# A change to a kernel

A Trainium2 kernel in raw Bass. Each change is traced through the code before it is run; then its result is given, and at the end why.

## The inputs

The reference program's inputs, by name, type and shape:

~~~text
x: float32 [2, 1024, 256]
ctx_1024: float32 [2, 154, 256]
L0_xattn_Wq: float32 [256, 256]
L0_xattn_bq: float32 [256]
L0_xattn_Wk: float32 [256, 256]
L0_xattn_bk: float32 [256]
L0_xattn_Wv: float32 [256, 256]
L0_xattn_bv: float32 [256]
L0_xattn_Wo: float32 [256, 256]
L0_xattn_bo: float32 [256]
L0_ffn_wr: float32 [256, 8]
L0_ffn_br: float32 [8]
L0_ffn_w1: float32 [8, 256, 1024]
L0_ffn_b1: float32 [8, 1024]
L0_ffn_w2: float32 [8, 1024, 256]
L0_ffn_b2: float32 [8, 256]
L1_xattn_wq: float32 [256, 1024]
L1_xattn_wk: float32 [256, 1024]
L1_xattn_wv: float32 [256, 1024]
L1_xattn_wo: float32 [1024, 256]
L1_xattn_bo: float32 [256]
L1_xattn_w1: float32 [256, 1024]
L1_xattn_b1: float32 [1024]
L1_xattn_w2: float32 [1024, 256]
L1_xattn_b2: float32 [256]
L1_xattn_ln1_g: float32 [256]
L1_xattn_ln1_b: float32 [256]
L1_xattn_ln2_g: float32 [256]
L1_xattn_ln2_b: float32 [256]
L1_ffn_norm_weight: float32 [256]
L1_ffn_router_weight: float32 [16, 256]
L1_ffn_router_bias: float32 [16]
L1_ffn_fc1_weight: float32 [12, 1024, 256]
L1_ffn_fc1_bias: float32 [12, 1024]
L1_ffn_fc2_weight: float32 [12, 256, 1024]
L1_ffn_fc2_bias: float32 [12, 256]
L1_ffn_constant_vectors: float32 [2, 256]
~~~

## The kernel

This version passes the check below. Parts that the changes do not touch are left out, as marked.

~~~python
import math
from contextlib import ExitStack
import concourse.bass as bass
from concourse import mybir
F32 = mybir.dt.float32
I32 = mybir.dt.int32
U32 = mybir.dt.uint32
F32R = mybir.dt.float32r
PARTS = ("high", "low")
ACT = mybir.ActivationFunctionType
ALU = mybir.AluOpType
X_AXIS = mybir.AxisListType.X
# ... lines 13 to 15 left out
BATCH, SEQ, CTX = 2, 1024, 154
N = BATCH * SEQ
TILES = N // P
TPB = SEQ // P
# ... lines 20 to 22 left out
HALF_HEADS = P // HD0
# ... lines 24 to 26 left out
GW = GROUP * CTX
# ... lines 28 to 35 left out
FC = F // P
# ... lines 37 to 41 left out
INNER = H1 * HD1
# ... lines 43 to 68 left out
    def then(self, ins):
        ins.then_inc(self.sem, 1)
        self.done += 1
        self.eng.wait_ge(self.sem, self.ahead + self.done)
# ... lines 73 to 92 left out
def at_least(eng, sem, value):
    if not isinstance(value, int) or value > 0:
# ... lines 95 to 104 left out
        last = nc.vector.bn_aggr(k.mv[:, t, :], k.stats[:, t, :])
    own.then(last)
    nc.vector.tensor_scalar(k.rstd[:, :], k.mv[:, :, 1], EPS, None, ALU.add).then_inc(sums, 1)
def apply_normalisation(k, t):
    return k.nc.vector.tensor_scalar(k.XN[:, t, :], k.X[:, t, :], k.mv[:, t, 0:1],
# ... lines 110 to 114 left out
def context_stage(k):
    nc = k.nc
    with ExitStack() as own_memory:
# ... lines 118 to 125 left out
        kT_parts = [sb(f"kT_{part}", [P, BATCH, HALVES, CTX], F32R) for part in PARTS]
# ... lines 127 to 141 left out
        with nc.Block() as block:
            @block.sync
            def _(sp):
# ... lines 145 to 147 left out
                for q in range(4):
                    sp.dma_start(k.X[:, q * TILES // 4:(q + 1) * TILES // 4, :],
# ... lines 150 to 186 left out
            def _(pool):
# ... lines 188 to 197 left out
                for q in range(4):
                    pool.wait_ge(x_kept, q + 1)
                    x = k.X[:, q * TILES // 4:(q + 1) * TILES // 4, :]
# ... lines 201 to 230 left out
            def _(dve):
# ... lines 232 to 237 left out
                for q in range(4):
                    dve.wait_ge(x_in[q], 16)
                    for t in range(q * TILES // 4, (q + 1) * TILES // 4):
                        last = nc.vector.bn_stats(k.stats[:, t, :], k.X[:, t, :])
# ... lines 242 to 308 left out
def attention0_stage(k):
    nc = k.nc
    k.stage_begins()
    with ExitStack() as own_memory:
# ... lines 313 to 317 left out
        qT = [sb(f"qT_{part}", [P, HALVES, P], F32R) for part in PARTS]
# ... lines 319 to 341 left out
        with nc.Block() as block:
            @block.tensor
            def _(pe):
# ... lines 345 to 418 left out
                def b_before(t, b):
                    return 0 if isinstance(t, int) and t == TPB else b
# ... lines 421 to 425 left out
                with pe.Fori(2, TPB) as t:
                    tile(t, 0, True, True)
                tile(TPB, 1, True, True)
                with pe.Fori(TPB + 1, TILES - 1) as t:
# ... lines 430 to 436 left out
            def _(pool):
                def stage_in(t):
                    at_least(pool, x_turned, t)
                    nc.gpsimd.tensor_copy(xin[:, :], k.XN[:, t, :]).then_inc(x_in_ready, 1)
# ... lines 441 to 445 left out
            def _(act):
                def raise_scores(t, h):
                    for g in (2 * h, 2 * h + 1):
                        act.wait_ge(shifted, 4 * t + g + 1)
                        part = k.probs[:, h, (g % 2) * GW:(g % 2 + 1) * GW]
                        nc.scalar.activation(part, part, ACT.Exp, scale=HD0 ** -0.5).then_inc(raised, 1)
# ... lines 452 to 478 left out
            def _(dve):
# ... lines 480 to 511 left out
                def divide(t, h):
                    out = k.PS[:, BANK_V, 0:HALF_HEADS * VW].rearrange("p (h v) -> p h v", v=VW)
                    part = inv[:, h * HALF_HEADS:(h + 1) * HALF_HEADS].rearrange("p (h a) -> p h a", a=1)
                    dve.wait_ge(summed, 2 * t + h + 1)
                    own.then(nc.vector.reciprocal(part, out[:, :, HD0:VW]))
                    at_least(dve, o_turned, t)
                    nc.vector.tensor_tensor(O[:, h * HALF_HEADS:(h + 1) * HALF_HEADS, :], out[:, :, 0:HD0],
                                            part.to_broadcast((P, HALF_HEADS, HD0)),
                                            ALU.mult).then_inc(divided, 1)
                def add_x(t):
                    dve.wait_ge(o_made, t + 1)
                    nc.vector.tensor_tensor(k.X[:, t, :], M[:, 0:D], k.X[:, t, :], ALU.add)\
                        .then_inc(x_added, 1)
                    dve.wait_ge(x_added, t + 1)
                    nc.vector.bn_stats(k.stats[:, t, :], k.X[:, t, :])
# ... lines 527 to 551 left out
def experts_stage(k, layer, count, slots, made, expert_of):
    nc = k.nc
    w1, w2, b1, b2 = (k.ap[f"{layer}{w}"] for w in ("w1", "w2", "b1", "b2"))
    HB = W * FC // 512
    CPB = FC // HB
    BANK_X, BANK_Y = 4, 5
    with ExitStack() as own_memory:
# ... lines 559 to 566 left out
        xT = [sb(f"rowsT_{part}", [P, 2, KC, W], F32R) for part in PARTS]
        h = sb("h", [P, FC, W])
        hT = [sb(f"hT_{part}", [P, 2, FC, W], F32R) for part in PARTS]
        w1_sb, w2_sb = sb("w1_sb", [P, KC, F]), sb("w2_sb", [P, FC, D])
        w1_parts = [sb(f"w1_{part}", [P, 2, KC, F], F32R) for part in PARTS]
        w2_parts = [sb(f"w2_{part}", [P, 2, FC, D], F32R) for part in PARTS]
# ... lines 573 to 584 left out
        def after(i, back=0):
# ... lines 586 to 589 left out
        def tiles(eng, one):
# ... lines 591 to 604 left out
        with nc.Block() as block:
            @block.sync
            def _(sp):
                def load(i):
# ... lines 609 to 619 left out
                    sp.dma_start(w2_sb[:, :, :], w2[bass.ds(e, 1), :, :, :]
# ... lines 621 to 633 left out
                tiles(sp, tile)
                load_last_bias(place(count - 1))
            @block.tensor
            def _(pe):
# ... lines 638 to 659 left out
                def down(i):
# ... lines 661 to 664 left out
                    for n in range(BLOCKS):
                        for f in range(FC):
                            last = product(nc, k.PS[:, BANK_Y + r, n * D:(n + 1) * D],
                                           lambda a: hT[a][:, r, f, n * P:(n + 1) * P],
                                           lambda b: w2_parts[b][:, r, f, :], f == 0, f == FC - 1)
# ... lines 670 to 677 left out
                tiles(pe, tile)
                down(place(count - 1))
            @block.scalar
            def _(act):
# ... lines 682 to 686 left out
                def high_w2(i):
# ... lines 688 to 690 left out
                    nc.scalar.activation(w2_parts[0][:, r, :, :], w2_sb[:, :, :], ACT.Copy).then_inc(w2_high, 1)
# ... lines 692 to 698 left out
                def bend(i, first):
# ... lines 700 to 702 left out
                    for q in range(HB):
# ... lines 704 to 712 left out
                        part = slice(q * CPB, (q + 1) * CPB)
                        nc.scalar.activation(hT[0][:, r, part, :], h[:, part, :], ACT.Copy).then_inc(h_high, 1)
# ... lines 715 to 724 left out
                tiles(act, tile)
            @block.gpsimd
            def _(pool):
# ... lines 728 to 736 left out
                tiles(pool, lambda i, first, last: store(i))
# ... lines 738 to 740 left out
            def _(dve):
# ... lines 742 to 747 left out
                def low_w2(i):
                    r = i[1]
                    dve.wait_ge(w2_high, after(i))
                    low(w2_parts[1][:, r, :, :], w2_sb[:, :, :], w2_parts[0][:, r, :, :]).then_inc(w2_ready, 1)
# ... lines 752 to 758 left out
                def low_h(i):
                    r = i[1]
                    for q in range(HB):
                        part = slice(q * CPB, (q + 1) * CPB)
                        dve.wait_ge(h_high, HB * after(i, 1) + q + 1)
                        low(hT[1][:, r, part, :], h[:, part, :], hT[0][:, r, part, :]).then_inc(h_ready, 1)
# ... lines 765 to 786 left out
                tiles(dve, tile)
                keep_y(place(count - 1))
def router_tensor(k, pe, experts, weights, xn_ready, turned, hT, hT_ready, scored):
    nc = k.nc
    for t in range(TILES + 2):
        if t < TILES:
            pe.wait_ge(xn_ready, t + 1)
            at_least(pe, hT_ready, t - 2)
            for c in range(KC):
                last = nc.tensor.transpose(k.PS[:, ROUTER_BANKS[t % 3], c * P:(c + 1) * P],
                                           k.XN[:, t, c * P:(c + 1) * P], k.ident)
# ... lines 798 to 826 left out
def route0_stage(k):
    nc = k.nc
    with ExitStack() as own_memory:
# ... lines 830 to 861 left out
        with nc.Block() as block:
# ... lines 863 to 913 left out
            def _(act):
# ... lines 915 to 932 left out
                for n in range(BATCH * IC):
                    b, i = divmod(n, IC)
                    act.wait_ge(m_made, n + 1)
                    nc.scalar.activation(k.keyval1[:, b, i, :], k.PS[:, M_BANKS[n % 2], 0:D],
# ... lines 937 to 1024 left out
                unit_keys(2)
                for n in range(BATCH * IC):
                    if n == 2:
                        unit_keys(3)
                    dve.wait_ge(kvT_made, n + 1)
                    at_least(dve, m_made, n - 1)
                    nc.vector.tensor_tensor(kvT[:, n % 2, :], k.PS[:, PAIR_BANKS[n % 2], 0:P], k.small["pairmask"],
                                            ALU.mult).then_inc(kvT_ready, 1)
def attention1_stage(k):
    nc = k.nc
    k.stage_begins()
    with ExitStack() as own_memory:
        def sb(name, shape, dt=F32):
            return own_memory.enter_context(nc.sbuf_tensor(name, shape, dt))
        def sem(name):
            return k.stage_semaphore(name)
        wq, w1, w2 = sb("wq", [P, KC, INNER]), sb("w1", [P, KC, F]), sb("w2", [P, FC, D])
        squares = sb("squares", [P, D])
        router_rows = sb("router_rows", [P, D])
        x2 = sb("x2", [P, D])
        n_measured, x2_ready = sem("n_measured"), sem("x2_ready")
        n_stats, n_mean, n_root, n_root2 = (sb(n, [P, width]) for n, width in (
            ("n_stats", 6), ("n_mean", 2), ("n_root", 1), ("n_root2", 1)))
        rT = sb("rT", [P, KC, P])
        n_summed, n_rooted, n_once, n_squared, n_summed2, n_rooted2, n_ready = (sem(n) for n in (
            "n_summed", "n_rooted", "n_once", "n_squared", "n_summed2", "n_rooted2", "n_ready"))
        r_turned, rT_ready, l_made, l_ready = (sem(n) for n in ("r_turned", "rT_ready", "l_made", "l_ready"))
        wq_in, w1_in, w2_in = sem("wq_in"), sem("w1_in"), sem("w2_in")
        fixed_high, fixed_ready = sem("fixed_high"), sem("fixed_ready")
        xhT_made, xhT_high, qnT_high, h_high, h_ready = (sem(n) for n in (
            "xhT_made", "xhT_high", "qnT_high", "h_high", "h_ready"))
        mean2 = sb("mean2", [P, TILES, 2])
        rstd2 = sb("rstd2", [P, TILES])
        xh = sb("xh", [P, D])
        xhT = sb("xhT", [P, KC, P])
        xhT_parts, qnT, hT_parts, wq_parts, w2_parts, kv_parts = (
            [sb(f"{name}_{part}", shape, F32R) for part in PARTS] for name, shape in (
                ("xhT", [P, KC, P]), ("qnT", [P, IC, P]), ("hT1", [P, FC, P]), ("wq1", [P, KC, INNER]),
                ("mw2", [P, FC, D]), ("keyval1", [P, BATCH, IC, D])))
        sq = sb("sq1", [P, INNER])
        ss = sb("ss1", [P, H1])
        rn = sb("rn1", [P, H1])
        qn = sb("qn", [P, INNER])
        qb = sb("qb", [P, 2, D])
        x1 = sb("x1", [P, 1, D])
        st1 = sb("st1", [P, 6])
        mv1 = sb("mv1", [P, 2])
        rs1 = sb("rs1", [P, 1])
        xh1 = sb("xh1", [P, D])
        xh1T = sb("xh1T", [P, KC, P])
        hT = sb("hT1", [P, FC, P])
        QT = TILES // 4
        made_in = [sem(f"made_in{q}") for q in range(4)]
        dve_own, x_whole = sem("dve_own"), sem("x_whole")
        sums, powers, sums2, powers2 = sem("sums"), sem("powers"), sem("sums2"), sem("powers2")
        xh_ready, xh_turned, xhT_ready = sem("xh_ready"), sem("xh_turned"), sem("xhT_ready")
        q_made, squared, q_summed, q_rooted, qn_ready = (sem(n) for n in (
            "q_made", "squared", "q_summed", "q_rooted", "qn_ready"))
        qn_turned, qnT_ready, o_made, x1_ready = (sem(n) for n in (
            "qn_turned", "qnT_ready", "o_made", "x1_ready"))
        x1_summed, x1_rooted, xh1_ready, xh1_turned, xh1T_ready = (sem(n) for n in (
# ... lines 1086 to 1098 stand in the diff
            def _(sp):
                for q in range(4):
                    sp.dma_start(k.XN[:, q * TILES // 4:(q + 1) * TILES // 4, :],
                                 k.made0[q * N // 4:(q + 1) * N // 4, :]
                                 .rearrange("(t p) d -> p t d", p=P)).then_inc(made_in[q], 16)
                    if q == 0:
                        sp.dma_start(wq[:, :, :], k.ap["wq1"]).then_inc(wq_in, 16)
                sp.dma_start(w1[:, :, :], k.ap["mw1"]).then_inc(w1_in, 16)
                sp.dma_start(w2[:, :, :], k.ap["mw2"]).then_inc(w2_in, 16)
                for a in range(0, 2 * N, ZM * P):
                    sp.dma_start(k.made1[a:a + ZM * P, :].rearrange("(p m) d -> p m d", m=ZM),
                                 k.zeros[:, :, 0:D]).then_inc(k.zeroed, 16)
            def turns(eng, one):
                one(0, "ba")
                one(1, "bcda")
                one(2, "becfdag")
                one(3, "becfdagn")
                one(4, "becrfldagn")
                with eng.Fori(5, TPB) as s:
                    one(s, "becrfldagn", 0)
                one(TPB, "becrfldagn", 0)
                with eng.Fori(TPB + 1, TILES - 1) as s:
                    one(s, "becrfldagn", 1)
                one(TILES - 1, "becrfldgn", 1)
                one(TILES, "ecrfldgn", 1)
                one(TILES + 1, "erflgn", 1)
                one(TILES + 2, "rln", 1)
                one(TILES + 3, "rl", 1)
            @block.tensor
            def _(pe):
                def a(t):
                    pe.wait_ge(xh_ready, t + 1)
                    if not isinstance(t, int) or t > 2:
                        pe.wait_ge(xh1T_ready, t - 2)
                    if not isinstance(t, int) or t > 4:
                        pe.wait_ge(l_ready, t - 4)
                    for c in range(KC):
                        last = nc.tensor.transpose(k.PS[:, BANK_T, c * P:(c + 1) * P], xh[:, c * P:(c + 1) * P],
                                                   k.ident)
                    last.then_inc(xh_turned, 1)
                def b(t):
                    pe.wait_ge(xhT_ready, t + 1)
                    at_least(pe, qn_ready, t)
                    for q in range(2):
                        for c in range(KC):
                            last = product(nc, k.PS[:, BANK_Q + q, :], lambda a: xhT_parts[a][:, c, :],
                                           lambda b: wq_parts[b][:, c, q * 512:(q + 1) * 512],
                                           c == 0, c == KC - 1)
                    last.then_inc(q_made, 1)
                def c(t):
                    pe.wait_ge(qn_ready, t + 1)
                    at_least(pe, qnT_ready, t)
                    for i in range(IC):
                        last = nc.tensor.transpose(k.PS[:, BANK_QT + i // 4, (i % 4) * P:(i % 4 + 1) * P],
                                                   qn[:, i * P:(i + 1) * P], k.ident)
                    last.then_inc(qn_turned, 1)
                def d(t, batch):
                    pe.wait_ge(qnT_ready, t + 1)
                    if not isinstance(t, int) or t > 0:
                        at_least(pe, x_ready, t - 1)
                    for i in range(IC):
                        last = product(nc, k.PS[:, BANK_Y, 0:D], lambda a: qnT[a][:, i, :],
                                       lambda b: kv_parts[b][:, batch, i, :], i == 0, i == IC - 1)
                    last.then_inc(o_made, 1)
                def e(t):
                    pe.wait_ge(xh1_ready, t + 1)
                    pe.wait_ge(xhT_ready, t + 3 if not isinstance(t, int) or t + 3 < TILES else TILES)
                    for c in range(KC):
                        last = nc.tensor.transpose(k.PS[:, BANK_T, c * P:(c + 1) * P],
                                                   xh1[:, c * P:(c + 1) * P], k.ident)
                    last.then_inc(xh1_turned, 1)
                def r(t, free):
                    pe.wait_ge(n_ready, t + 1)
                    pe.wait_ge(xh1T_ready, free)
                    if isinstance(t, int) and t >= TILES - 2:
                        pe.wait_ge(l_ready, t)
                    for c in range(KC):
                        last = nc.tensor.transpose(k.PS[:, BANK_T, c * P:(c + 1) * P],
                                                   router_rows[:, c * P:(c + 1) * P], k.ident)
                    last.then_inc(r_turned, 1)
                def l(t):
                    pe.wait_ge(rT_ready, t + 1)
                    for c in range(KC):
                        last = nc.tensor.matmul(k.PS[:, BANK_T, 0:E1], rT[:, c, :], k.small["wr1"][:, c, :],
                                                start=c == 0, stop=c == KC - 1)
                    last.then_inc(l_made, 1)
                def f(t):
                    pe.wait_ge(xh1T_ready, t + 1)
                    for q in range(2):
                        at_least(pe, bent, 2 * (t - 1) + q + 1)
                        for f in range(4 * q, 4 * q + 4):
                            for c in range(KC):
                                last = nc.tensor.matmul(k.PS[:, BANK_H + q, (f - 4 * q) * P:(f - 4 * q + 1) * P],
                                                        w1[:, c, f * P:(f + 1) * P], xh1T[:, c, :],
                                                        start=c == 0, stop=c == KC - 1)
                        last.then_inc(upped, 1)
                def g(t, last_x1):
                    pe.wait_ge(h_ready, 2 * t + 2)
                    pe.wait_ge(x1_ready, last_x1)
                    for f in range(FC):
                        last = product(nc, k.PS[:, BANK_Y, 0:D], lambda a: hT_parts[a][:, f, :],
                                       lambda b: w2_parts[b][:, f, :], f == 0, f == FC - 1)
                    last.then_inc(downed, 1)
                def turn(s, steps, batch=0):
                    if isinstance(s, int) and s in FIXED:
                        pe.wait_ge(fixed_ready, FIXED[s])
                        if s == 2:
                            pe.wait_ge(w1_in, 16)
                    for step in steps:
                        if step == "a":
                            a(s + 1)
                        elif step == "b":
                            b(s)
                        elif step == "c":
                            c(s - 1)
                        elif step == "d":
                            d(s - 1, batch)
                        elif step == "e":
                            e(s - 2)
                        elif step == "f":
                            f(s - 2)
                        elif step == "r":
                            r(s - 4, TILES if isinstance(s, int) and s > TILES + 1 else s - 1)
                        elif step == "l":
                            l(s - 4)
                        elif step == "g":
                            g(s - 2, TILES if isinstance(s, int) and s > TILES else s)
                a(0)
                turns(pe, turn)
# ... lines 1228 to 1234 stand in the diff
                    act.wait_ge(xhT_made, t + 1)
                    at_least(act, q_made, t)
                    nc.scalar.activation(xhT_parts[0][:, :, :], xhT[:, :, :], ACT.Copy).then_inc(xhT_high, 1)
                def square(t):
                    act.wait_ge(q_made, t + 1)
                    at_least(act, q_summed, t)
                    nc.scalar.activation(sq[:, :], k.PS[:, BANK_Q:BANK_Q + 2, :], ACT.Square)\
                        .then_inc(squared, 1)
                def square_n(t):
                    act.wait_ge(n_once, t + 1)
                    at_least(act, n_summed2, t)
                    nc.scalar.activation(squares[:, :], k.XN[:, t, :], ACT.Square).then_inc(n_squared, 1)
                def keep_r(t):
                    act.wait_ge(r_turned, t + 1)
                    at_least(act, l_made, t)
                    nc.scalar.activation(rT[:, :, :], k.PS[:, BANK_T, 0:D].rearrange("p (c q) -> p c q", c=KC),
                                         ACT.Copy).then_inc(rT_ready, 1)
                def keep_q(t):
                    act.wait_ge(qn_turned, t + 1)
                    at_least(act, o_made, t)
                    nc.scalar.activation(qnT[0][:, :, :], k.PS[:, BANK_QT:BANK_QT + 2, :]
                                         .rearrange("p b (c q) -> p (b c) q", c=4), ACT.Copy)\
                        .then_inc(qnT_high, 1)
                def bend(t):
                    at_least(act, downed, t)
                    for q in range(2):
                        act.wait_ge(upped, 2 * t + q + 1)
                        at_least(act, h_ready, 2 * (t - 1) + q + 1)
                        for f in range(4 * q, 4 * q + 4):
                            last = nc.scalar.activation(
                                hT[:, f, :], k.PS[:, BANK_H + q, (f - 4 * q) * P:(f - 4 * q + 1) * P],
                                ACT.Gelu, bias=k.small["mb1"][:, f:f + 1])
                        last.then_inc(bent, 1)
                        act.wait_ge(bent, 2 * t + q + 1)
                        part = slice(4 * q, 4 * q + 4)
                        nc.scalar.activation(hT_parts[0][:, part, :], hT[:, part, :], ACT.Copy)\
                            .then_inc(h_high, 1)
                def turn(s, steps, batch=0):
                    if "b" in steps:
                        square(s)
                    if "n" in steps:
                        square_n(s - 3)
                    if "c" in steps:
# ... lines 1278 to 1301 stand in the diff
                def root_q(t):
                    pool.wait_ge(q_summed, t + 1)
                    at_least(pool, qn_ready, t)
                    nc.gpsimd.tensor_tensor(rn[:, :], ss[:, :], k.half_pos[:, 0:H1], ALU.pow)\
                        .then_inc(q_rooted, 1)
                def root_n(t, of, summed, rooted):
                    pool.wait_ge(summed, t + 1)
                    nc.gpsimd.tensor_tensor(of[:, :], of[:, :], k.half_neg[:, 0:1], ALU.pow).then_inc(rooted, 1)
                def root_x1(t):
                    pool.wait_ge(x1_summed, t + 1)
# ... lines 1312 to 1328 stand in the diff
                own = Own(dve, dve_own)
                def low(to, of, high):
                    return nc.vector.tensor_tensor(to, of, high.bitcast(F32), ALU.subtract)
# ... lines 1332 to 1360 stand in the diff
                        .then_inc(sums2, 1)
                def normalise_again(t):
                    at_least(dve, xh_turned, t)
                    nc.vector.tensor_scalar(xh[:, :], k.XN[:, t, :], mean2[:, t, 0:1], rstd2[:, bass.ds(t, 1)],
                                            ALU.subtract, ALU.mult).then_inc(xh_ready, 1)
                def keep_xh(t):
                    dve.wait_ge(xh_turned, t + 1)
                    at_least(dve, xhT_high, t)
                    at_least(dve, q_made, t)
                    for c in range(KC):
                        last = nc.vector.tensor_scalar(xhT[:, c, :], k.PS[:, BANK_T, c * P:(c + 1) * P],
                                                       k.small["g1"][:, c:c + 1], k.small["be1"][:, c:c + 1],
                                                       ALU.mult, ALU.add)
                    last.then_inc(xhT_made, 1)
                def low_xh(t):
                    dve.wait_ge(xhT_high, t + 1)
                    low(xhT_parts[1][:, :, :], xhT[:, :, :], xhT_parts[0][:, :, :]).then_inc(xhT_ready, 1)
                def sum_q(t):
                    dve.wait_ge(squared, t + 1)
                    at_least(dve, q_rooted, t)
                    nc.vector.tensor_reduce(ss[:, :], sq[:, :].rearrange("p (h d) -> p h d", h=H1),
                                            X_AXIS, ALU.add).then_inc(q_summed, 1)
                def unit_q(t):
                    dve.wait_ge(q_rooted, t + 1)
                    own.then(nc.vector.tensor_scalar(rn[:, :], rn[:, :], 1e-12, None, ALU.max))
                    own.then(nc.vector.reciprocal(rn[:, :], rn[:, :]))
                    at_least(dve, qn_turned, t)
                    nc.vector.tensor_tensor(
                        qn[:, :].rearrange("p (h d) -> p h d", h=H1),
                        k.PS[:, BANK_Q:BANK_Q + 2, :].rearrange("p b (h d) -> p (b h) d", d=HD1),
                        wide(rn[:, :], (P, H1, HD1), 2), ALU.mult).then_inc(qn_ready, 1)
                def low_q(t):
                    dve.wait_ge(qnT_high, t + 1)
                    low(qnT[1][:, :, :], k.PS[:, BANK_QT:BANK_QT + 2, :].rearrange("p b (c q) -> p (b c) q", c=4),
                        qnT[0][:, :, :]).then_inc(qnT_ready, 1)
                def low_h(t, q):
                    part = slice(4 * q, 4 * q + 4)
                    dve.wait_ge(h_high, 2 * t + q + 1)
                    low(hT_parts[1][:, part, :], hT[:, part, :], hT_parts[0][:, part, :]).then_inc(h_ready, 1)
                def add_bias(t):
                    own.then(nc.vector.tensor_tensor(qb[:, 0, :], k.XN[:, t, :], k.small["bo1"][:, :], ALU.add))
                def residual(t):
                    dve.wait_ge(o_made, t + 1)
                    nc.vector.tensor_tensor(x1[:, 0, :], k.PS[:, BANK_Y, 0:D], qb[:, 0, :], ALU.add)\
                        .then_inc(x1_ready, 1)
                def measure_x1(t):
                    dve.wait_ge(x1_ready, t + 1)
                    own.then(nc.vector.bn_stats(st1[:, :], x1[:, 0, :]))
                    nc.vector.tensor_tensor(qb[:, 1, :], k.X[:, t, :], k.small["mb2"][:, :], ALU.add)
                    own.then(nc.vector.bn_aggr(mv1[:, :], st1[:, :]))
                    nc.vector.tensor_scalar(rs1[:, :], mv1[:, 1:2], EPS, None, ALU.add).then_inc(x1_summed, 1)
                    own.then(nc.vector.tensor_tensor(k.X[:, t, :], qb[:, 1, :], x1[:, 0, :], ALU.add))
                def normalise_x1(t):
                    dve.wait_ge(x1_rooted, t + 1)
                    at_least(dve, xh1_turned, t)
                    nc.vector.tensor_scalar(xh1[:, :], x1[:, 0, :], mv1[:, 0:1], rs1[:, 0:1],
                                            ALU.subtract, ALU.mult).then_inc(xh1_ready, 1)
                def keep_xh1(t):
                    dve.wait_ge(xh1_turned, t + 1)
                    at_least(dve, upped, 2 * t)
                    for c in range(KC):
                        last = nc.vector.tensor_scalar(xh1T[:, c, :], k.PS[:, BANK_T, c * P:(c + 1) * P],
                                                       k.small["g2"][:, c:c + 1], k.small["be2"][:, c:c + 1],
                                                       ALU.mult, ALU.add)
                    last.then_inc(xh1T_ready, 1)
                def finish(t):
                    dve.wait_ge(downed, t + 1)
                    nc.vector.tensor_tensor(x2[:, :], k.PS[:, BANK_Y, 0:D], k.X[:, t, :], ALU.add)\
                        .then_inc(x2_ready, 1)
                    nc.vector.tensor_tensor(k.X[:, t, :], k.PS[:, BANK_Y, 0:D], k.X[:, t, :], ALU.add)\
                        .then_inc(x_ready, 1)
                    dve.wait_ge(x2_ready, t + 1)
                    own.then(nc.vector.bn_stats(n_stats[:, :], x2[:, :]))
                def measure_n(t):
                    nc.vector.bn_aggr(n_mean[:, :], n_stats[:, :]).then_inc(n_measured, 1)
                    dve.wait_ge(n_measured, t + 1)
                    nc.vector.tensor_scalar(n_root[:, :], n_mean[:, 1:2], EPS, None, ALU.add).then_inc(n_summed, 1)
                def normalise_n(t):
                    dve.wait_ge(n_rooted, t + 1)
                    nc.vector.tensor_scalar(k.XN[:, t, :], k.X[:, t, :], n_mean[:, 0:1], n_root[:, 0:1],
                                            ALU.subtract, ALU.mult).then_inc(n_once, 1)
                def sum_n(t):
                    dve.wait_ge(n_squared, t + 1)
                    own.then(nc.vector.tensor_reduce(n_root2[:, :], squares[:, :], X_AXIS, ALU.add))
                    nc.vector.tensor_scalar(n_root2[:, :], n_root2[:, :], 1.0 / D, EPS, ALU.mult, ALU.add)\
                        .then_inc(n_summed2, 1)
                def weigh_n(t):
                    dve.wait_ge(n_rooted2, t + 1)
                    at_least(dve, r_turned, t)
                    for to in (router_rows[:, :], k.XN[:, t, :]):
                        last = nc.vector.scalar_tensor_tensor(to, k.XN[:, t, :], n_root2[:, 0:1], k.small["nw"],
                                                              ALU.mult, ALU.mult)
                    last.then_inc(n_ready, 1)
                def keep_logits(t):
                    dve.wait_ge(l_made, t + 1)
# ... lines 1456 to 1461 stand in the diff
                        measure_n(s - 3)
                    if "b" in steps:
                        sum_q(s)
                    if "n" in steps:
                        normalise_n(s - 3)
                    if "a" in steps:
                        normalise_again(s + 1)
                    if "d" in steps:
                        add_bias(s - 1)
                    if "c" in steps:
                        low_q(s - 1)
                    if "b" in steps:
                        unit_q(s)
                    if "l" in steps:
                        keep_logits(s - 4)
                    if "f" in steps:
                        low_h(s - 2, 0)
                        low_h(s - 2, 1)
                    if "d" in steps:
                        residual(s - 1)
                    if "a" in steps:
                        keep_xh(s + 1)
                    if "n" in steps:
                        sum_n(s - 3)
                    if "d" in steps:
                        measure_x1(s - 1)
                    if "a" in steps:
# ... lines 1489 to 1494 stand in the diff
                        finish(s - 2)
# ... lines 1496 to 1514 stand in the diff
                low_xh(0)
                turns(dve, counted)
def route1_stage(k):
    nc = k.nc
    with ExitStack() as own_memory:
        def sb(name, shape, dt=F32):
            return own_memory.enter_context(nc.sbuf_tensor(name, shape, dt))
        def sem(name):
            return k.stage_semaphore(name)
        wide3 = [P, TILES, E1]
        logits = k.logits1
        probs, first, second, both = (sb(n, wide3) for n in ("probs1", "first", "second", "both"))
        rank, work = (sb(n, wide3) for n in ("rank1", "work1"))
        earlier = sb("earlier1", [P, TILES + 1, E1])
        top, total, kept, gate_sum = (sb(n, [P, TILES]) for n in ("top1", "total1", "kept1", "gate_sum"))
        gate = sb("gate", [P, 2, TILES])
        where = sb("where", [P, 2, TILES])
        drop = sb("drop", [P, 2, TILES])
        dve_own, raising, raised = sem("dve_own"), sem("raising"), sem("raised")
        chosen, ranked, rows_known, scattered = sem("chosen"), sem("ranked"), sem("rows_known"), sem("scattered")
        numbers_set = sem("numbers_set")
        with nc.Block() as block:
            @block.tensor
            def _(pe):
                pe.wait_ge(chosen, 1)
                nc.tensor.matmul(k.PS[:, 3, 0:TILES * E1], k.small["tri"][:, :], both[:, :, :],
                                 start=True, stop=False)
                nc.tensor.matmul(k.PS[:, 3, 0:TILES * E1], k.small["ones"][:, :], earlier[:, 0:TILES, :],
                                 start=False, stop=True).then_inc(ranked, 1)
            @block.scalar
            def _(act):
                act.wait_ge(raising, 1)
                nc.scalar.activation(probs[:, :, :], probs[:, :, :], ACT.Exp).then_inc(raised, 1)
            @block.gpsimd
            def _(pool):
                pool.wait_ge(k.zeroed, 16 * (SLOT_STORES + 2 * N // (ZM * P)))
                for n in range(2):
                    pool.wait_ge(rows_known, n + 1)
                    if n:
                        pool.wait_ge(scattered, 16 * TILES)
                        nc.gpsimd.tensor_scalar(k.rows_out[:, :, D], k.rows_out[:, :, D], float(N), None, ALU.add)\
                            .then_inc(numbers_set, 1)
                        pool.wait_ge(numbers_set, 1)
                    for t in range(TILES):
                        nc.gpsimd.indirect_dma_start(
                            out=k.slots1, out_offset=bass.IndirectOffsetOnAxis(ap=k.slot1[:, n, t:t + 1], axis=0),
                            in_=k.rows_out[:, t, :], in_offset=None, bounds_check=ROWS1 - 1,
                            oob_is_err=False).then_inc(scattered, 16)
                pool.wait_ge(scattered, 16 * 2 * TILES)
            @block.vector
            def _(dve):
                own = Own(dve, dve_own)
                own.then(nc.vector.tensor_reduce(top[:, :], logits[:, :, :], X_AXIS, ALU.max))
                nc.vector.tensor_tensor(probs[:, :, :], logits[:, :, :], wide(top[:, :], wide3, 2),
                                        ALU.subtract).then_inc(raising, 1)
                dve.wait_ge(raising, 1)
                order = k.small["order1"][:, :]
                first_of_largest(k, own, first[:, :, :], logits[:, :, :], top[:, :], order, E1)
                own.then(nc.vector.tensor_scalar(work[:, :, :], first[:, :, :], -3e38, None, ALU.mult))
                own.then(nc.vector.tensor_tensor(logits[:, :, :], logits[:, :, :], work[:, :, :], ALU.add))
                first_of_largest(k, own, second[:, :, :], logits[:, :, :], top[:, :], order, E1)
# ... lines 1576 to 1617 left out
                for t in range(TILES):
                    own.then(nc.vector.scalar_tensor_tensor(k.X[:, t, :], k.XN[:, t, :], k.plain[:, t, 1:2],
                                                            k.X[:, t, :], ALU.mult, ALU.add))
                    for c in range(2):
                        own.then(nc.vector.scalar_tensor_tensor(
                            k.X[:, t, :], k.small["cv"][:, c, :], k.plain[:, t, 2 + c:3 + c], k.X[:, t, :],
                            ALU.mult, ALU.add))
def combine_stage(k):
    nc = k.nc
    with ExitStack() as own_memory:
# ... lines 1628 to 1631 left out
        made_in = [sem(f"made_in{q}") for q in range(4)]
        own_sem, x_ready, stored = sem("dve_own"), sem("x_ready"), sem("stored")
        with nc.Block() as block:
            @block.scalar
            def _(act):
                for q in range(4):
                    for n in range(2):
                        act.dma_start(Y[:, n, q * PART:(q + 1) * PART, :],
                                      k.made1[n * N + q * PART * P:n * N + (q + 1) * PART * P, :]
                                      .rearrange("(t p) d -> p t d", p=P)).then_inc(made_in[q], 16)
            @block.vector
            def _(dve):
                own = Own(dve, own_sem)
                for t in range(TILES):
                    dve.wait_ge(made_in[t // PART], 16 * 2)
                    own.then(nc.vector.scalar_tensor_tensor(k.X[:, t, :], Y[:, 0, t, :], k.gate1[:, 0, t:t + 1],
                                                            k.X[:, t, :], ALU.mult, ALU.add))
                    nc.vector.scalar_tensor_tensor(k.X[:, t, :], Y[:, 1, t, :], k.gate1[:, 1, t:t + 1],
                                                   k.X[:, t, :], ALU.mult, ALU.add).then_inc(x_ready, 1)
            @block.sync
            def _(sp):
                for t in range(0, TILES, 2):
                    sp.wait_ge(x_ready, t + 2)
                    sp.dma_start(k.out[t * P:(t + 2) * P, :].rearrange("(t p) d -> p t d", p=P),
                                 k.X[:, t:t + 2, :]).then_inc(stored, 16)
                sp.wait_ge(stored, 16 * TILES // 2)
def build(nc, ap, out):
    with ExitStack() as ctx:
# ... lines 1660 to 1670 left out
        k.X = sb("X", [P, TILES, D])
        k.rows_out = sb("rows_out", [P, TILES, D + 1])
        k.XN = k.rows_out[:, :, 0:D]
# ... lines 1674 to 1680 left out
        k.keyval1 = sb("keyval1", [P, BATCH, IC, D])
# ... lines 1682 to 1684 left out
        for name, shape in SMALL:
            spread, width = name in BROADCAST, math.prod(shape[1:])
            part = (k.spread_pack if spread else k.plain_pack)[:, at[spread]:at[spread] + width]
            at[spread] += width
            k.small[name] = part if len(shape) == 2 else part.rearrange("p (a b) -> p a b", a=shape[1])
# ... lines 1690 to 1693 left out
        with ExitStack() as keyval:
# ... lines 1695 to 1700 left out
            with ExitStack() as first:
                def sb1(name, shape):
                    return first.enter_context(nc.sbuf_tensor(name, shape, F32))
                k.keys0 = [first.enter_context(nc.sbuf_tensor(
                    f"keys0_{part}", [P, BATCH, HALVES, HALF_HEADS, CTX], F32R)) for part in PARTS]
# ... lines 1706 to 1738 left out
def lay_out(inputs):
# ... lines 1740 to 1751 left out
    part = np.arange(P)
    e8, e16 = np.arange(E0), np.arange(E1)
    laid = {
# ... lines 1755 to 1762 left out
        "headmask": f32(part[:, None] // HD0 == np.arange(HALF_HEADS)),
        "pairmask": f32(part[:, None] // HD1 == part[None, :] // HD1),
# ... lines 1765 to 1780 left out
        "tri": f32(part[:, None] < part[None, :]), "ones": np.ones((P, P), np.float32),
        "ident": np.eye(P, dtype=np.float32),
        "token_no": f32(part[:, None] + P * np.arange(TILES)),
# ... lines 1784 to 1793 left out
~~~

## The check

Each version is built for the chip and then run in the instruction-level simulator with its race detector on. The run must end, and the outputs must be finite and agree with the reference within bounds. A version can fail by a data race, a semaphore race, a deadlock, NaN or inf, wrong values, a read of memory that it has not written, or a refusal by the build. The simulator fills memory that was never written with NaN and refuses most reads of bytes that still belong to an earlier tile.

## Change 1, to the kernel above

~~~diff
--- before.py
+++ after.py
@@ -1086,13 +1086,14 @@
             "x1_summed", "x1_rooted", "xh1_ready", "xh1_turned", "xh1T_ready"))
         upped, bent, downed, x_ready = (sem(n) for n in (
             "upped", "bent", "downed", "x_ready"))
-        FIXED = {0: 1, 1: 2, 2: 4}
+        PREPARED = {2: 1, 3: 2, 4: 3}
+        FIXED = {0: 1, 1: 2, 2: 3, TPB + 1: 4}
         BANK_Q, BANK_QT, BANK_H, BANK_Y, BANK_T = 0, 2, 4, 6, 7
         def fixed(n, part):
             source, parts = ((wq[:, :, :], [w[:, :, :] for w in wq_parts]),
                              (k.keyval1[:, 0, :, :], [w[:, 0, :, :] for w in kv_parts]),
-                             (k.keyval1[:, 1, :, :], [w[:, 1, :, :] for w in kv_parts]),
-                             (w2[:, :, :], [w[:, :, :] for w in w2_parts]))[n]
+                             (w2[:, :, :], [w[:, :, :] for w in w2_parts]),
+                             (k.keyval1[:, 1, :, :], [w[:, 1, :, :] for w in kv_parts]))[n]
             return source if part is None else parts[part]
         with nc.Block() as block:
             @block.sync
@@ -1228,7 +1229,7 @@
             @block.scalar
             def _(act):
                 def high_fixed(n):
-                    if n in (0, 3):
+                    if n in (0, 2):
                         act.wait_ge(w2_in if n else wq_in, 16)
                     nc.scalar.activation(fixed(n, 0), fixed(n, None), ACT.Copy).then_inc(fixed_high, 1)
                 def high_xh(t):
@@ -1278,24 +1279,31 @@
                         keep_q(s - 1)
                     if "r" in steps:
                         keep_r(s - 4)
-                    if isinstance(s, int) and s < 2:
-                        high_fixed(s + 2)
+                    if isinstance(s, int) and s in (1, 4):
+                        high_fixed(2 if s == 1 else 3)
                     if "f" in steps:
                         bend(s - 2)
                     if "a" in steps:
                         high_xh(s + 1)
+                high_fixed(0)
                 high_fixed(1)
-                high_fixed(0)
                 high_xh(0)
                 turns(act, turn)
             @block.gpsimd
             def _(pool):
                 k.clear_spent()
-                def prepare(q):
+                def add_made(q):
+                    part = slice(q * QT, (q + 1) * QT)
+                    pool.wait_ge(made_in[q], 16)
+                    nc.gpsimd.tensor_tensor(k.X[:, part, :], k.X[:, part, :], k.XN[:, part, :], ALU.add)\
+                        .then_inc(x_whole, 1)
+                def roots(q):
                     part = slice(q * QT, (q + 1) * QT)
                     pool.wait_ge(sums, q + 1)
                     nc.gpsimd.tensor_tensor(k.rstd[:, part], k.rstd[:, part], k.half_neg[:, 0:QT],
                                             ALU.pow).then_inc(powers, 1)
+                def roots2(q):
+                    part = slice(q * QT, (q + 1) * QT)
                     pool.wait_ge(sums2, q + 1)
                     nc.gpsimd.tensor_tensor(rstd2[:, part], rstd2[:, part], k.half_neg[:, 0:QT], ALU.pow)\
                         .then_inc(powers2, 1)
@@ -1312,17 +1320,24 @@
                     nc.gpsimd.tensor_tensor(rs1[:, :], rs1[:, :], k.half_neg[:, 0:1], ALU.pow)\
                         .then_inc(x1_rooted, 1)
                 def turn(s, steps, batch=0):
+                    q = PREPARED.get(s) if isinstance(s, int) else None
+                    if q:
+                        roots(q)
                     if "n" in steps:
                         root_n(s - 3, n_root, n_summed, n_rooted)
                     if "b" in steps:
                         root_q(s)
                     if "n" in steps:
                         root_n(s - 3, n_root2, n_summed2, n_rooted2)
+                    if q:
+                        roots2(q)
                     if "d" in steps:
                         root_x1(s - 1)
-                    if isinstance(s, int) and s < 3:
-                        prepare(s + 1)
-                prepare(0)
+                    if q and q < 3:
+                        add_made(q + 1)
+                roots(0)
+                roots2(0)
+                add_made(1)
                 turns(pool, turn)
             @block.vector
             def _(dve):
@@ -1332,29 +1347,33 @@
                 def low_fixed(n, done):
                     dve.wait_ge(fixed_high, done)
                     low(fixed(n, 1), fixed(n, None), fixed(n, 0)).then_inc(fixed_ready, 1)
-                def prepare(q):
-                    tiles = range(q * QT, (q + 1) * QT)
+                def measure(q):
                     part = slice(q * QT, (q + 1) * QT)
-                    dve.wait_ge(made_in[q], 16)
-                    for t in tiles:
-                        last = nc.vector.tensor_tensor(k.X[:, t, :], k.X[:, t, :], k.XN[:, t, :], ALU.add)
-                    own.then(last)
-                    for t in tiles:
+                    if q == 0:
+                        dve.wait_ge(made_in[0], 16)
+                        for t in range(QT):
+                            last = nc.vector.tensor_tensor(k.X[:, t, :], k.X[:, t, :], k.XN[:, t, :], ALU.add)
+                        own.then(last)
+                    else:
+                        dve.wait_ge(x_whole, q)
+                    for t in range(q * QT, (q + 1) * QT):
                         last = nc.vector.bn_stats(k.stats[:, t, :], k.X[:, t, :])
                     own.then(last)
-                    for t in tiles:
+                    for t in range(q * QT, (q + 1) * QT):
                         last = nc.vector.bn_aggr(k.mv[:, t, :], k.stats[:, t, :])
                     own.then(last)
                     nc.vector.tensor_scalar(k.rstd[:, part], k.mv[:, part, 1], EPS, None, ALU.add)\
                         .then_inc(sums, 1)
+                def normalise(q):
+                    part = slice(q * QT, (q + 1) * QT)
                     dve.wait_ge(powers, q + 1)
-                    for t in tiles:
+                    for t in range(q * QT, (q + 1) * QT):
                         last = apply_normalisation(k, t)
                     own.then(last)
-                    for t in tiles:
+                    for t in range(q * QT, (q + 1) * QT):
                         last = nc.vector.bn_stats(k.stats[:, t, :], k.XN[:, t, :])
                     own.then(last)
-                    for t in tiles:
+                    for t in range(q * QT, (q + 1) * QT):
                         last = nc.vector.bn_aggr(mean2[:, t, :], k.stats[:, t, :])
                     own.then(last)
                     nc.vector.tensor_scalar(rstd2[:, part], mean2[:, part, 1], EPS, None, ALU.add)\
@@ -1456,6 +1475,9 @@
                     nc.vector.tensor_tensor(k.logits1[:, t, :], k.PS[:, BANK_T, 0:E1], k.small["br1"],
                                             ALU.add).then_inc(l_ready, 1)
                 def turn(s, steps, batch=0):
+                    q = PREPARED.get(s) if isinstance(s, int) else None
+                    if q:
+                        measure(q)
                     if "e" in steps:
                         keep_xh1(s - 2)
                     if "n" in steps:
@@ -1489,6 +1511,8 @@
                         low_xh(s + 1)
                     if "d" in steps:
                         normalise_x1(s - 1)
+                    if q:
+                        normalise(q)
                     if "n" in steps:
                         weigh_n(s - 3)
                     if "g" in steps:
@@ -1496,19 +1520,20 @@
                 def counted(s, steps, batch=0):
                     if isinstance(s, int):
                         turn(s, steps, batch)
-                        if s < 2:
-                            low_fixed(s + 2, s + 3)
-                        if s < 3:
-                            prepare(s + 1)
-                            dve.wait_ge(powers2, s + 2)
+                        if s == 0:
+                            low_fixed(1, 2)
+                        if s in (1, 5 - 1):
+                            low_fixed(*((2, 3) if s == 1 else (3, 4)))
+                        if s in PREPARED:
+                            dve.wait_ge(powers2, PREPARED[s] + 1)
                     else:
                         first, turns_ = (5, TPB - 5) if batch == 0 else (TPB + 1, TPB - 2)
                         own.enter(s, first, 8)
                         turn(s, steps, batch)
                         own.leave(turns_)
-                prepare(0)
-                low_fixed(0, 2)
-                low_fixed(1, 2)
+                measure(0)
+                low_fixed(0, 1)
+                normalise(0)
                 dve.wait_ge(powers2, 1)
                 normalise_again(0)
                 keep_xh(0)
~~~

### Trace

1. Hunks in the diff's order.
- Names: `PREPARED = {2: 1, 3: 2, 4: 3}` is added, and `FIXED` becomes `{0: 1, 1: 2, 2: 3, TPB + 1: 4}`. In `fixed`, index 2 is now w2 and index 3 is batch 1 of keyval1.
- Scalar `high_fixed`: the DMA wait is for n in (0, 2).
- Scalar turn: fixed 2 is copied at s=1 and fixed 3 at s=4. The prologue order is 0, 1.
- Pool: `prepare` is split into `roots` (sums, powers) and `roots2` (sums2, powers2). `add_made` is new (made_in, x_whole; X and XN).
- Pool turn: `roots(q)` comes first, `roots2(q)` before root_x1, and `add_made(q+1)` last. The prologue is roots(0), roots2(0), add_made(1).
- Vector: `prepare` is split into `measure` and `normalise`. `measure(q)` opens the turn, and `normalise(q)` follows `normalise_x1`.
- Vector `counted`: low_fixed moves to s=0, 1 and 4, the powers2 wait moves to turns 2 to 4, and the prologue changes.

2. Fixed operands, prologue. Scalar issues high_fixed(0) and high_fixed(1), giving fixed_high 1 and 2. Vector `low_fixed(0, 1)` waits for 1 and makes fixed_ready 1. At the end of vector turn 0, `low_fixed(1, 2)` waits for 2 and makes fixed_ready 2. The tensor engine waits for 1 at s=0 (wq) and for 2 at s=1, where d(0) uses keyval batch 0. These counts match the order in `fixed`.

3. Fixed 2 is w2. Scalar turn 1 issues high_fixed(2) after `wait_ge(w2_in, 16)`, giving fixed_high 3. Vector turn 1 ends with `low_fixed(2, 3)`, giving fixed_ready 3. Tensor turn 2 waits for 3, and g(0) first reads w2_parts there. Does vector turn 1 need anything from tensor turn 2? Its steps "bcda" need q_made 2, o_made 1 and xh_turned 3, all from tensor turns up to 1. No cycle here.

4. Fixed 3 is keyval batch 1, and its wait is keyed at `TPB + 1` = 9. Is that wait ever emitted? `turns` gives s as a Python int for 0 to 4, then 8, then 15 to 19. The value 9 comes only from `with eng.Fori(TPB + 1, TILES - 1) as s`, where s is a register and `isinstance(s, int)` fails. The wait for fixed_ready 4 is therefore never emitted. The first reader is d(8, 1) in turn 9, and the writer is the vector's `low_fixed(3, 4)` at the end of turn 4. Tensor turn 9 waits for later vector increments such as qnT_ready 9. The Trainium skill says a vector instruction that follows without a wait is not fenced by the one before, but many own waits lie between. It comes late in the stage, and whether it counts depends on whether those later vector increments cover `low_fixed(3, 4)`.

5. Prologue of the quarters. Vector measure(0) waits for made_in[0], adds X and XN for tiles 0 to 3, and takes sums to 1. Pool roots(0) waits for sums 1 and takes powers to 1. Vector normalise(0) waits for powers 1 and takes sums2 to 1. Pool roots2(0) waits for sums2 1 and takes powers2 to 1. The vector wait for powers2 1 is met. Pool add_made(1) then waits for made_in[1] and takes x_whole to 1. It touches tiles 4 to 7 of X and XN, while the vector works on tiles 0 to 3. Those bytes are disjoint.

6. Operands of add_made: X and XN are both SBUF F32, and tensor_tensor add on Pool is legal because nothing is in PSUM. XN is a strided view of rows_out with width D.

7. Is each quarter ready before its first tile is used? normalise_again(4) runs in turn 3, and quarter 1 is scheduled for turn 2. Tile 8 is used in turn 7 with quarter 2 in turn 3. Tile 12 is used in turn 11 with quarter 3 in turn 4. The placement by turn is early enough, provided the turns finish.

8. Turns 0 and 1 on Pool. PREPARED.get gives None for both. Turn 0 issues root_q(0). Turn 1, steps "bcda", issues root_q(1) and root_x1(0), so x1_rooted is 1. Vector turn 1 waits in normalise_x1(0) for x1_rooted 1. It is met, because no roots2 stands in front.

9. Turn 2, steps "becfdag", q = 1. Pool's order is:
- roots(1): `wait_ge(sums, 2)`
- root_q(2): q_summed 3
- roots2(1): `pool.wait_ge(sums2, q + 1)`, that is sums2 2
- root_x1(1): x1_summed 2, then x1_rooted becomes 2
- add_made(2)

Vector's order is:
- measure(1): waits for x_whole 1 and takes sums to 2
- keep_xh1(0), sum_q(2), normalise_again(3), add_bias(1), low_q(1), unit_q(2)
- low_h(0), residual(1), keep_xh(3)
- measure_x1(1): x1_summed becomes 2
- low_xh(3)
- normalise_x1(1): `dve.wait_ge(x1_rooted, t + 1)` with t=1, that is x1_rooted 2
- normalise(1): would take sums2 to 2

10. Can both sides pass? Pool meets roots(1) and root_q(2) from measure(1) and sum_q(2), then stops in roots2(1) for sums2 2. So far sums2 holds 1 from normalise(0), and the next increment is at the end of normalise(1). Vector stops in normalise_x1(1) for x1_rooted 2. It holds 1 from root_x1(0), and root_x1(1) stands behind roots2(1) on Pool. Each wait sits on an in-order instruction stream ahead of the instruction that would release the other.

11. Does another increment break the cycle? The root_n calls pass n_rooted and n_rooted2, not x1_rooted, and "n" is not in the steps of turn 2 anyway. sums2 is incremented only in `normalise`. The condition `if q:` is true for q=1 on both engines. In the earlier kernel `prepare` came after root_x1 on Pool and after the whole vector turn, so those waits did not cross. Here they do, on every schedule.

12. Could a race show first? Up to this point add_made(1) is ordered by x_whole before measure(1) reads X tiles 4 to 7. add_made(2) is never reached. k.stats for tiles 4 to 7 is written by measure(1) after the quarter 0 work, on the same engine. The PSUM steps before turn 2 keep their waits.

13. Weighing. The unemitted fixed_ready 4 wait belongs to turn 9 and is only a possible fault. The crossed waits in turn 2 are certain and come far earlier: Vector waits for x1_rooted 2 and Pool waits for sums2 2. The forecast is that the attention1 stage stops in turn 2 with these two engines waiting on each other and the rest starved behind them.

Verdict before the run: it deadlocks (chance of passing: 2 in 100).

### Result

The version deadlocked.

~~~text
DeadlockException: Deadlock detected!
simulate(): machine quiescent with 11 timeline(s) still parked — deadlock:
  Core 0: DVE waits for PL, PL waits for DVE.
  The program has branches, so an instruction said to be still to come may never run.
  Core 0: DVE is stuck at I-5509 (EventSemaphore, just before kernel.py:1435): x1_rooted_135 (Sem213) is 1 and must be >= 2. PL I-5250 (TensorTensor, kernel.py:1320) would add 1, but comes 1 instruction after I-5248, where PL is stuck; 7 more instructions would add to it.
  Core 0: PL is stuck at I-5248 (TensorTensor, kernel.py:1308): sums2_120 (Sem198) is 1 and must be >= 2. DVE I-5527 (TensorScalarPtr, kernel.py:1379) would add 1, but comes 14 instructions after I-5509, where DVE is stuck; 2 more instructions would add to it.
  Core 0: PE is stuck at I-4007 (EventSemaphore, just before kernel.py:1168): xh1_ready_136 (Sem214) is 1 and must be >= 2. DVE I-5510 (TensorScalarPtr, kernel.py:1435) would add 1, but comes 1 instruction after I-5509, 
~~~

## Trying a fix

Step 10 found it: DVE at I-5509 lacks `x1_rooted` 2, PL at I-5248 lacks `sums2` 2; PE's `xh1_ready` wait, cut off, follows. `root_x1` must precede `roots2(q)`, matching Vector's order. Step 4's unemitted wait needs a Python-integer key: `TPB`, the last before batch 1.

~~~diff
--- before.py
+++ after.py
@@ -1088,5 +1088,5 @@
             "upped", "bent", "downed", "x_ready"))
         PREPARED = {2: 1, 3: 2, 4: 3}
-        FIXED = {0: 1, 1: 2, 2: 3, TPB + 1: 4}
+        FIXED = {0: 1, 1: 2, 2: 3, TPB: 4}
         BANK_Q, BANK_QT, BANK_H, BANK_Y, BANK_T = 0, 2, 4, 6, 7
         def fixed(n, part):
@@ -1330,8 +1330,8 @@
                     if "n" in steps:
                         root_n(s - 3, n_root2, n_summed2, n_rooted2)
+                    if "d" in steps:
+                        root_x1(s - 1)
                     if q:
                         roots2(q)
-                    if "d" in steps:
-                        root_x1(s - 1)
                     if q and q < 3:
                         add_made(q + 1)
~~~

In turns 2 to 4 Pool now serves `root_x1` before `roots2(q)`, the order in which Vector runs `measure_x1`, `normalise_x1` and `normalise`. `add_made(q + 1)` still precedes the next `measure`. Turn 8 is a Python integer, so its wait for `fixed_ready` 4 is emitted; Vector supplies it after turn 4. No count or allocation changes. A race hidden behind the deadlock, perhaps between split preparation and left-out lines, is the remaining risk, and a small one. Chance of passing: 90 in 100.

The patched version passed the check.

The run confirms that the crossed waits are gone; the patched version was not run on a chip. The swap cures the deadlock and keeps the split preparation and `add_made`. The need for the `FIXED` hunk is not proven. It emits the wait in turn 8, one turn before `d(8, 1)` first reads batch 1, with the Vector subtraction that releases it (`low_fixed(3, 4)`) issued at the end of turn 4.

## Why change 1 failed

The deciding rule comes from the code and the message, and the Trainium skill's pages on TensorE and on debugging hangs agree: the GpSimd and Vector queues are strict FIFO, and an unsatisfiable set of waits hangs. The base kernel was safe because Pool's `prepare(s + 1)` followed `root_x1` and Vector's `prepare` followed its whole turn. A chip would hang too (not run).

The trace in hindsight. Steps 9 to 11 decided it: both turn-2 orders were written out, and other increments were ruled out.

Step 4 rightly found a wait that is never emitted. The failing run stopped before the first reader in turn 9, so it neither confirms nor refutes a fault there.

To carry over. When a block that two engines run together is split and its pieces are placed inside each engine's turn, write out both issue orders for each turn that holds the pieces and differs in its steps. Then check that no piece's wait stands ahead of an increment that the other engine needs, directly or through a third engine, before it reaches the matching piece.
